# A change to a kernel

A Trainium2 kernel in raw Bass. Each change is traced through the code before it is run; then its result is given, and at the end why.

## The inputs

From the reference program:

~~~python
kernel_name = 'mk_conv_attn_hybrid_d2_conv_nhwc128_8b78d5'
~~~

The reference program's inputs, by name, type and shape:

~~~text
x: float32 [4, 32, 128, 128]
L0_conv_key_w: float32 [1, 16, 16, 9, 2]
L0_conv_key_skip_w: float32 [1, 16]
L0_conv_key_skip_b: float32 [16]
L0_conv_query_w: float32 [1, 16, 16, 9, 2]
L0_conv_query_skip_w: float32 [1, 16]
L0_conv_query_skip_b: float32 [16]
L0_conv_value_w: float32 [1, 16, 16, 9, 2]
L0_conv_value_skip_w: float32 [1, 16]
L0_conv_value_skip_b: float32 [16]
L0_conv_proj_w: float32 [16, 1, 32, 17, 2]
L0_conv_proj_skip_w: float32 [16, 1]
L0_conv_proj_skip_b: float32 [1]
L0_conv_norm1_g: float32 [1]
L0_conv_norm1_b: float32 [1]
L0_conv_attn_norm_g: float32 [1]
L0_conv_attn_norm_b: float32 [1]
L0_conv_norm2_g: float32 [1]
L0_conv_norm2_b: float32 [1]
L0_conv_mixer_w1: float32 [1, 1, 32, 17, 2]
L0_conv_mixer_skip_w1: float32 [1, 1]
L0_conv_mixer_skip_b1: float32 [1]
L0_conv_mixer_norm_g1: float32 [1]
L0_conv_mixer_norm_b1: float32 [1]
L0_conv_mixer_w2: float32 [1, 1, 32, 17, 2]
L0_conv_mixer_skip_w2: float32 [1, 1]
L0_conv_mixer_skip_b2: float32 [1]
L0_conv_mixer_norm_g2: float32 [1]
L0_conv_mixer_norm_b2: float32 [1]
L0_conv_mixer_out_g: float32 [1]
L0_conv_mixer_out_b: float32 [1]
L1_attn_rotation_params: float32 [16384]
L1_attn_entangle_params: float32 [16384]
L1_attn_Wq: float32 [128, 128]
L1_attn_Wk: float32 [128, 128]
L1_attn_Wv: float32 [128, 128]
L1_ffn_router_w: float32 [128, 8]
L1_ffn_router_b: float32 [8]
L1_ffn_expert_w: float32 [8, 128, 128]
L1_ffn_expert_b: float32 [8, 128]
~~~

## The kernel

This version passes the check below. Parts that the changes do not touch are left out, as marked.

~~~python
from contextlib import ExitStack
import numpy as np
import concourse.bass as bass
from concourse import mybir
F32 = mybir.dt.float32
F32R = mybir.dt.float32r
F16 = mybir.dt.float16
ALU = mybir.AluOpType
ACT = mybir.ActivationFunctionType
AX = mybir.AxisListType
P = 128
NB, NT, NH, NW = 4, 32, 128, 128
NI = NB * NT
# ... lines 14 to 17 left out
FM = 2 * K17
# ... lines 19 to 27 left out
NG = NI // GRP
UN = 4
TRIPLES = (NI + 2) // 3
# ... lines 31 to 38 left out
EXPERTS = 8
# ... lines 40 to 44 left out
def tables():
    n = np.arange(P)[:, None]
    k = np.arange(K33)[None, :]
    dft = np.concatenate([np.cos(2 * np.pi * n * k / P), np.sin(2 * np.pi * n * k / P)], 1) / P
    dft[:, K33] = 0.0
    k = np.arange(K17)[:, None]
    idft = np.zeros((P, P))
    idft[:K17] = np.cos(2 * np.pi * k * n.T / P)
    idft[K17:FM] = np.sin(2 * np.pi * k * n.T / P)
    twice = np.where(np.arange(P) % K17 > 0, 2.0, 1.0)[:, None]
    batch = np.kron(np.eye(NB), np.ones((NT, NT))) / NT
    low = np.zeros((ROWS, K17))
# ... lines 57 to 59 left out
    low[0, 0] = 1
    few = np.zeros((P, 5))
# ... lines 62 to 64 left out
    few[36:39, 2:5] = 64 * np.eye(3)
    assert low.sum() == 2 * 136 + 1 and (low[0:8, 1:9] == 2).all() and (low[18:26, 1:9] == 2).all()
    var = np.zeros((2, K17, 2, K17))
    var[:, 1:, :, 1:] = 1
    var[0, 0, :, 1:] = 2
    var[:, 1:, 0, 0] = 0.5
    tie = np.arange(EXPERTS)[None, :] < np.arange(EXPERTS)[:, None]
    axis = np.full(P, P ** -0.5)
    axis[P - 1] -= 1.0
    house = np.eye(P) - 2.0 / (axis @ axis) * np.outer(axis, axis)
    house[:, P - 1] = 0.0
    pick = np.zeros((P, 2))
    pick[P - 1, 0] = 1.0
    def on_all(a):
        return np.broadcast_to(a.reshape(1, -1), (P, a.size))
# ... lines 80 to 86 stand in the diff
    for name, a in parts:
        where[name] = (at, at + a.shape[1])
        at += a.shape[1]
    return np.concatenate([a for _, a in parts], 1).astype(np.float32), where
class Names(dict):
    def __getattr__(self, name):
        return self[name]
# ... lines 94 to 103 left out
        self.before, self.per = self.n, per
# ... lines 105 to 115 left out
def semaphores(nc, held, stage, names):
    made = {n: nc.alloc_semaphore(f"{stage}_{n}") for n in names.split()}
    held.extend(made.values())
    return Names(made)
def memory(nc, ctx, where):
    m = Views()
    def sb(scope, name, shape, dtype=F32):
        return scope.enter_context(nc.sbuf_tensor(name, shape, dtype))
    m.b = sb(ctx, "images_b", [P, NI, NW])
    keep = sb(ctx, "keep", [P, where['pick'][1]])
    m.keep = keep
    m.ident = keep[:, 0:P]
    m.tie = keep[:, slice(*where['tie'])].rearrange("p (i j) -> p i j", i=EXPERTS)
    m.house = keep[:, slice(*where['house'])]
    m.pick = keep[:, slice(*where['pick'])]
# ... lines 131 to 139 left out
    m.st = shared[:, 0:6 * NI].rearrange("p (t s) -> p t s", s=6)
    with ExitStack() as l0:
        m.a = sb(l0, "images_a", [P, NI, NW])
        c0 = where['dft'][0]
        m.tab = sb(l0, "table", [P, where['var'][1] - c0])
        def tab(name, rows=P):
            lo, hi = where[name]
# ... lines 147 to 153 stand in the diff
        m.feat = pair[:, 0, :].rearrange("p (x y) -> p x y", x=FM)
        m.coef = pair[:, 1, :].rearrange("p (x y) -> p x y", x=FM)
        mixw = sb(l0, "mixer_weights", [P, 2 * NM])
        m.mixw = mixw[:, :].rearrange("p (r k c) -> p r k c", r=ROWS, c=2)
        m.feat0 = mixw[:, :].rearrange("p (x y) -> p x y", x=FM)
        f = sb(l0, "features", [P, FQ * FQ])
        m.ft = f[:, :].rearrange("p (x y) -> p x y", x=FQ)
        m.half17H, m.half17L = (f[:, P * K17 * i:P * K17 * (i + 1)].bitcast(F16).rearrange("p (t x) -> p t x", t=P)
                                for i in (0, 1))
# ... lines 163 to 170 stand in the diff
        m.modesT = r[:, 0:1280].rearrange("p (k c t) -> p k c t", k=5, c=2)
        m.wT = r[:, 1280:1920].rearrange("p (k c h) -> p k c h", k=5, c=2)
        m.stat = r[:, 0:768].rearrange("p (t s) -> p t s", t=P)
        m.aff = r[:, 768:768 + 8 * P].rearrange("p (k t) -> p k t", k=8)
        m.halfH = sb(l0, "half_inverse_high", [P, 2, GRP * NW], F16)[0:3 * FM]
# ... lines 176 to 182 stand in the diff
        m.norms = [norms[:, 32 * i:32 * i + 32] for i in range(5)]
        m.rstd, m.back = m.norms[3], m.norms[4]
        dfts = sb(l0, "transform_pair", [P, 2, FQ], F16)
        m.dftH, m.dftL = dfts[:, 0, :], dfts[:, 1, :]
        m.dft17P = dfts[:, :, :].rearrange("p c (s k) -> p c s k", s=2)[:, :, :, 0:K17]
        m.ust = shared[:, :].rearrange("p (s t w) -> p s t w", s=2, t=GRP)
# ... lines 189 to 192 left out
    m.three = m.threes.rearrange("p (j h) -> p j h", j=3)[0:3 * FM]
    m.square = m.a[:, :, :].rearrange("p a b -> p (a b)")[:, 0:FM * FM]
    m.spreadc, m.shift, m.row8 = m.turned[:, 1408:1536], m.turned[:, 1536:1664], m.turned[0:1, 1664:1792]
    m.slots = b[:, 8448:8448 + SLOTS * GRP * NW].rearrange("p (s t w) -> p s t w", s=SLOTS, t=GRP)
    m.h33H = b[:, 8448:8448 + P * K33].bitcast(F16).rearrange("p (t x) -> p t x", t=P)
    m.h33L = m.spare[:, 0:P * K33].bitcast(F16).rearrange("p (t x) -> p t x", t=P)
# ... lines 199 to 225 left out
    m.fk = sb(late, "token_factors", [P, 4, NI])
    m.fac = m.fk
    m.w8H = sb(late, "expert_weights_high", [P, EXPERTS * D + 2 * EXPERTS], F16)[:, :]
    m.w8L = sb(late, "expert_weights_low", [P, EXPERTS * D], F16)[:, :]
# ... lines 230 to 232 left out
    with ExitStack() as l1:
        m.vH = sb(l1, "tokens_high", [P, 2, KT, D], F16)
        m.vL = sb(l1, "tokens_low", [P, 2, KT, D], F16)
        m.kH = sb(l1, "keys_high", [P, 2, SEQ], F16)
        m.kL = sb(l1, "keys_low", [P, 2, SEQ], F16)
        m.qH = sb(l1, "queries_high", [P, 2, QW], F16)
        m.qL = sb(l1, "queries_low", [P, 2, QW], F16)
        m.inner = sb(l1, "inner", [P, 2, QW])
        m.wt = sb(l1, "weights", [P, 2, QW])
        m.wH = sb(l1, "weights_high", [P, DEEP, QW], F16)
        m.wL = sb(l1, "weights_low", [P, DEEP, QW], F16)
        m.oS = sb(l1, "sums", [P, QW])
        m.oH = sb(l1, "sums_high", [P, QW], F16)
        m.oL = sb(l1, "sums_low", [P, QW], F16)
        m.centred = sb(l1, "centred", [P, 2, 4, D])
        m.mapH = sb(l1, "maps_high", [P, 2 * D], F16)
        m.mapL = sb(l1, "maps_low", [P, 2 * D], F16)
        m.gH = sb(l1, "form_high", [P, D], F16)
        m.gL = sb(l1, "form_low", [P, D], F16)
        m.wvH = sb(l1, "value_map_high", [P, D + 2], F16)
        m.wvL = sb(l1, "value_map_low", [P, D + 2], F16)
        m.identH = sb(l1, "identity_half", [P, P], F16)
# ... lines 255 to 261 left out
        weights = sb(l1, "maps_and_expert_weights", [P, 18 * D])
        m.raw = weights[:, 0:5 * D].rearrange("p (k d) -> p k d", k=5)
        m.rawT = weights[:, 5 * D:10 * D].rearrange("p (k d) -> p k d", k=5)
        m.both = weights[:, 10 * D:13 * D]
        m.housed = weights[:, 13 * D:16 * D]
        m.housedT = weights[:, 16 * D:18 * D]
        m.w8 = weights[:, 0:EXPERTS * D + EXPERTS]
        m.bias = weights[:, EXPERTS * D + EXPERTS:2 * (EXPERTS * D + EXPERTS)]
# ... lines 270 to 273 left out
    with ExitStack() as l2:
        m.lnH = sb(l2, "normed_high", [P, RING, GRP, P], F16)
        m.lnL = sb(l2, "normed_low", [P, RING, GRP, P], F16)
# ... lines 277 to 279 left out
        m.gate = sb(l2, "gates", [P, NI, EXPERTS])
# ... lines 281 to 284 left out
        m.one = sb(l2, "scaled_sum", [P, 2, D])
# ... lines 286 to 288 left out
def stage_tokens(nc, held, m, ins, const):
    s = semaphores(nc, held, "tokens", "dft tables x0 x1 x2 x3 weights cleared scalars v sums averaged added rooted split "
                                       "first copied spread picked fixed high low second evicted wready wturned wcopied")
# ... lines 292 to 295 left out
    cols = ins['x'].rearrange("b t h w -> h (b t) w")
# ... lines 297 to 302 left out
    inside, mean, var, rstd, _ = m.norms
    wide = m.wide
    ready, shift = wide[:, 0:P], wide[:, P:2 * P]
# ... lines 306 to 309 left out
    with nc.Block() as block:
        @block.sync
        def _(sp):
            for g in range(NG):
                if g >= SLOTS:
                    sp.wait_ge(s.first, g - SLOTS + 1)
                sp.dma_start(m.slots[:, g % SLOTS], cols[:, g * GRP:g * GRP + GRP, :]).then_inc(slot[g % SLOTS], 16)
# ... lines 317 to 320 left out
        def _(pool):
            pool.memset(m.feat, 0.0).then_inc(s.cleared, 1)
            pool.wait_ge(s.dft, 16)
            pool.tensor_scalar(m.scaled, m.dft, 128.0, None, ALU.mult).then_inc(s.split, 1)
            pool.wait_ge(s.split, 1)
            pool.tensor_copy(m.dftH, m.scaled).then_inc(s.split, 1)
            pool.wait_ge(s.split, 2)
            pool.tensor_tensor(m.dftL, m.scaled, m.dftH, ALU.subtract).then_inc(s.split, 1)
            pool.memset(m.turned, 0.0)
            pool.memset(m.unity, 1.0)
            pool.wait_ge(s.tables, 48)
            pool.tensor_copy(m.rowsH, m.three).then_inc(s.split, 1)
# ... lines 333 to 339 stand in the diff
            def scalar(i):
                src = ins[SCALARS[i]]
                if len(src.shape) == 2:
                    src = src.rearrange("a b -> (a b)")
                act.dma_start(m.sc[:, i:i + 1], src.partition_broadcast(P)).then_inc(s.scalars, 16)
            def conv(i):
                n = convs[i]
                w = ins[f'L0_conv_{n}_skip_w'].rearrange("a b -> (a b)")
                act.dma_start(m.skips[:, 16 * i:16 * i + 16], w.partition_broadcast(P)).then_inc(s.scalars, 16)
                if n == 'proj':
                    w = ins['L0_conv_proj_w'][:, 0]
                    act.dma_start(m.wraw[48:64, 0:16], w[:, 0:16]).then_inc(s.weights, 16)
                    act.dma_start(m.wraw[48:64, K17 + 1:ROWS], w[:, 31:15:-1]).then_inc(s.weights, 16)
# ... lines 353 to 356 left out
                act.dma_start(m.wraw[16 * i:16 * i + 16, 0:8, 0:9], w[:, 0:8]).then_inc(s.weights, 16)
                act.dma_start(m.wraw[16 * i:16 * i + 16, K17 + 1:K17 + 9, 0:9], w[:, 15:7:-1]).then_inc(s.weights, 16)
            act.dma_start(m.dft, const[:, nt:nt + FQ]).then_inc(s.dft, 16)
            act.dma_start(m.keep[:, :], const[:, 0:nt]).then_inc(s.tables, 16)
            act.dma_start(m.tab[:, FQ:], const[:, nt + FQ:nt + m.tab.shape[1]]).then_inc(s.tables, 16)
            act.dma_start(m.threes, const[:, nt + m.tab.shape[1]:]).then_inc(s.tables, 16)
            act.wait_ge(s.cleared, 1)
            act.wait_ge(s.dft, 16)
            act.activation(m.col[:, 12:13], m.dft[:, 0:1], ACT.Sqrt)
            with nc.allow_non_contiguous_dma(reason="skip weights and biases, a few numbers"):
                for g in range(NG):
                    act.wait_ge(s.first, g + 1)
                    act.copy(m.half33[:, g * GRP:g * GRP + GRP, :],
                             m.ps[g % 4][:, 0:GRP * FQ].rearrange("p (t x) -> p t x", t=GRP)).then_inc(s.copied, 1)
# ... lines 371 to 374 left out
                    if g == 29:
                        act.wait_ge(s.added, 1)
                        act.activation(rstd, var, ACT.Sqrt).then_inc(s.rooted, 1)
# ... lines 378 to 389 left out
            act.wait_ge(s.added, 2)
# ... lines 391 to 397 left out
            act.wait_ge(s.weights, 16 * 8)
            act.wait_ge(s.scalars, 16 * (len(SCALARS) + 7))
        @block.tensor
        def _(pe):
            pe.wait_ge(s.dft, 16)
            for g in range(NG):
                pe.wait_ge(slot[g % SLOTS], 16 * (g // SLOTS + 1))
                reached(pe, s.copied, g - 3)
                for j in range(GRP):
                    mm = pe.matmul(m.ps[g % 4][:, j * FQ:j * FQ + FQ], m.slots[:, g % SLOTS, j, :], m.dft,
                                   start=True, stop=True)
                mm.then_inc(s.first, 1)
                if g == 26:
                    pe.wait_ge(s.tables, 48)
                    pe.wait_ge(s.sums, 1)
                    pe.matmul(m.ps[4][:, 0:32], m.batch, total, start=True, stop=True).then_inc(s.averaged, 1)
                if g == 28:
                    pe.wait_ge(s.sums, 2)
                    pe.matmul(m.ps[5][:, 0:32], m.batch, var, start=True, stop=True).then_inc(s.averaged, 1)
            pe.wait_ge(s.spread, 1)
            pe.matmul(m.ps[6][:, 0:NB], ready, m.ident[:, 0:P:NT], start=True, stop=True)
            pe.matmul(m.ps[6][:, NB:2 * NB], shift, m.ident[:, 0:P:NT], start=True, stop=True).then_inc(s.picked, 1)
            pe.wait_ge(s.split, 7)
            pe.wait_ge(s.wready, 1)
            pe.wait_ge(s.copied, NG)
# ... lines 423 to 444 left out
        def _(vec):
            c = Chain(vec, s.v)
            pairs = gs.rearrange("p q g (e k) -> p g q e k", e=2)
            for q in range(4):
# ... lines 449 to 451 left out
                if q == 1:
                    vec.wait_ge(s.weights, 16 * 8)
                    vec.wait_ge(s.split, 7)
# ... lines 455 to 468 left out
            vec.tensor_scalar(var, m.ps[5][:, 0:32], EPS, None, ALU.add).then_inc(s.added, 1)
# ... lines 470 to 481 left out
            vec.wait_ge(s.copied, NG)
# ... lines 483 to 502 left out
            vec.scalar_tensor_tensor(out=m.col[:, 3:4], in0=m.col[:, 6:7], scalar=1.0 / PIX, in1=m.col[:, 3:4],
                                     op0=ALU.mult, op1=ALU.add).then_inc(s.added, 1)
# ... lines 505 to 526 left out
    c.step(vec.scalar_tensor_tensor(out=im[:, 0:K17], in0=sc, scalar=-1.0, in1=cs, op0=ALU.mult, op1=ALU.subtract))
def effective_weights(vec, c, m, work):
# ... lines 529 to 542 left out
    for cpt, half in ((0, wre), (1, wim)):
        vec.tensor_copy(m.fewW[:, cpt, 0:36].rearrange("p (j i) -> p j i", j=4), over(half[:, 0:9, 0], 1, 4))
        vec.tensor_copy(m.fewW[:, cpt, 36:FEW], half[:, 0, 0:1].to_broadcast([64, 3]))
        pick = m.lowW[:, cpt].rearrange("p (a r k) -> p a r k", a=2, r=8)
        vec.tensor_copy(pick[:, 0], half[:, 0:8, 1:9])
        vec.tensor_copy(pick[:, 1], half[:, 18:26, 1:9])
def stage_modes(nc, held, m):
    s = semaphores(nc, held, "modes", "v modes weights high turned copied gram")
# ... lines 551 to 554 left out
    with nc.Block() as block:
        @block.vector
        def _(vec):
# ... lines 558 to 586 left out
            for part in (0, 1):
                v = m.modes[:, part].rearrange("p (r k) -> p r k", r=ROWS)
                pick = m.lowX[:, part].rearrange("p (a r k) -> p a r k", a=2, r=8)
# ... lines 590 to 655 left out
        def _(pe):
# ... lines 657 to 669 left out
            for k in range(HC):
                pe.wait_ge(s.copied, k // 4 + 1)
# ... lines 672 to 674 left out
        def _(act):
            for r, cs in enumerate(hbanks):
                act.wait_ge(s.turned, r + 1)
                act.copy(m.gramT[:, cs[0]:cs[-1] + 1, :].rearrange("p c t -> p (c t)"),
                         m.ps[r % NBK][:, 0:P * len(cs)]).then_inc(s.copied, 1)
            n = len(hbanks)
            for u, rows in enumerate((P, FEW)):
                act.wait_ge(s.turned, n + u + 1)
                act.copy(m.modesT[0:rows, u].rearrange("p c t -> p (c t)"), m.ps[(n + u) % NBK][0:rows, 0:2 * P])\
                    .then_inc(s.copied, 1)
# ... lines 685 to 692 left out
def stage_scores(nc, held, m):
    s = semaphores(nc, held, "scores", "v p0 p1 p2 p3 p4 done sub exp cleared mixed mixc")
    w = weight_views(m)
    ready = [s.p0, s.p1, s.p2, s.p3, s.p4]
    left = [(0, 0), (1, 1), (0, 1), (2, 0)]
    with nc.Block() as block:
# ... lines 699 to 702 left out
        def _(vec):
            c = Chain(vec, s.v)
            for j in (0, 1):
                x, a = operands(j)
                vec.tensor_tensor(m.prod[:, j], x, a, ALU.mult).then_inc(ready[j], 1)
            vec.tensor_tensor(m.few[0:FEW], over(m.modesT[0:FEW, 1, 0, :], 1, HEADS), over(m.aS[0:FEW], 2, P), ALU.mult)\
                .then_inc(ready[4], 1)
            x, a = operands(2, SPLIT)
            vec.tensor_tensor(m.prod[:, 2, SPLIT:], x, a, ALU.mult).then_inc(ready[2], 1)
# ... lines 712 to 722 left out
            vec.wait_ge(s.cleared, 2)
# ... lines 724 to 740 left out
        def _(pool):
            pool.wait_ge(s.done, 1)
            pool.memset(m.probT, 0.0).then_inc(s.cleared, 1)
            pool.memset(m.mixT, 0.0).then_inc(s.cleared, 1)
        @block.scalar
        def _(act):
            for h in range(SPLIT):
                ins = act.activation(m.prod[:, 2, h, :], m.modesT[:, 0, 1, :], ACT.Copy, scale=m.aA[:, 0, h:h + 1])
            ins.then_inc(ready[2], 1)
            for h in range(HEADS):
                ins = act.activation(m.prod[:, 3, h, :], m.modesT[:, 0, 0, :], ACT.Copy, scale=m.aA[:, 2, h:h + 1])
            ins.then_inc(ready[3], 1)
# ... lines 753 to 756 left out
        def _(pe):
            for j in (0, 1, 4, 2, 3):
                pe.wait_ge(ready[j], 2 if j == 2 else 1)
# ... lines 760 to 769 left out
def stage_mix(nc, held, m, mix):
    s = semaphores(nc, held, "mix", "v mixed added stored xm odd used scaled summed free reduced turned copied low kept summed_up offset")
# ... lines 772 to 776 left out
    with nc.Block() as block:
        @block.tensor
        def _(pe):
# ... lines 780 to 801 left out
            for k, (m0, n) in enumerate(MT):
                pe.wait_ge(s.reduced, k + 1)
                if k == 0:
                    pe.wait_ge(s.used, len(steps))
# ... lines 806 to 811 left out
        def _(act):
# ... lines 813 to 815 left out
            for i, (k, q) in enumerate(steps):
# ... lines 817 to 823 left out
                for j in range(2 * i, min(2 * i + 2, NCH)):
# ... lines 825 to 827 left out
                    act.activation(m.a[:, :, 4 * j:4 * j + 4], m.ps[6 + j % 2].rearrange("p (h w) -> p h w", w=4), ACT.Identity,
                                   scale=m.rstd[:, j:j + 1], bias=m.norms[0][:, j:j + 1]).then_inc(s.added, 1)
            for k, (m0, n) in enumerate(MT):
                act.wait_ge(s.turned, k + 1)
                src = m.ps[k % 3][:, 0:2 * P].rearrange("p (c n) -> p c n", c=2)[:, :, 0:n]
                act.copy(m.modes[:, :, m0:m0 + n], src).then_inc(s.copied, 1)
        @block.sync
        def _(sp):
            for q in range(4):
                sp.wait_ge(s.added, NCH)
# ... lines 838 to 840 left out
        def _(vec):
# ... lines 842 to 849 left out
            for i, (k, q) in enumerate(steps):
# ... lines 851 to 853 left out
                for j, part, u in ((1, 1, w.ui), (0, 0, w.ur), (2, 0, w.ui)):
                    src = m.ps[2 * (i % 3) + part][0:n, :].rearrange("p (h t) -> p h t", h=4)
                    ins = vec.tensor_tensor(m.zprod[i % 4][0:n, j], src, over(u[0:n, k, 4 * q:4 * q + 4], 2, P), ALU.mult)
                    if j == 1:
                        ins.then_inc(s.odd, 1)
                ins.then_inc(s.used, 1)
# ... lines 860 to 863 left out
            vec.wait_ge(s.copied, len(MT))
            form_coefficients(vec, m, m.modes[:, 0], m.modes[:, 1])
        @block.gpsimd
        def _(pool):
            for i, (k, q) in enumerate(steps):
                n = MT[k][1]
                pool.wait_ge(s.used, i + 1)
# ... lines 871 to 884 left out
    return vec.scalar_tensor_tensor(out=g[:, 0, :, 1], in0=ip, scalar=-1.0, in1=im_, op0=ALU.mult, op1=ALU.subtract)
COEF_BANKS = [list(range(i, min(FM, i + 4))) for i in range(0, FM, 4)]
# ... lines 887 to 896 left out
def group(images, g):
    return images[:, bass.ds(g * GRP, GRP), :]
def banked(m, bank):
    return m.ps[bank][:, :].rearrange("p (t w) -> p t w", t=GRP)
def image_sets():
    return [(q, j, [g for g in range(4 * q, min(4 * q + 4, TRIPLES)) if 3 * g + j < NI])
# ... lines 903 to 909 stand in the diff
    gain = {'proj': m.col[:, 26:27], 'mix1': m.col[:, 28:29], 'mix2': m.col[:, 21:22]}[kind]
    def images(store, b):
        q, j, gs = sets[b]
        return store[:, 12 * q + j:12 * q + j + 3 * len(gs) - 2:3, :]
    def width(b):
        return len(sets[b][2])
    def spread(flat, n):
        return flat[:, 0:n * NW].rearrange("p (t w) -> p t w", t=n)
    def turned(r):
        n = len(COEF_BANKS[r])
        return m.ps[2 + r % 6][0:FM, 0:n * P].rearrange("p (t x) -> p t x", x=n)
    def first_mixer(pool):
        scratch = m.ft.rearrange("p x y -> p (x y)")
        zr, zi, t1, t2, wide = (scratch[:, NM * k:NM * k + (NM if k < 4 else 2 * NM)] for k in range(5))
        half = scratch[:, 0:FM * FM].rearrange("p (x y) -> p x y", x=FM)
        n = 0
        def then(e):
            nonlocal n
            n += 1
            e.then_inc(s.algebra, 1)
            pool.wait_ge(s.algebra, n)
        pool.memset(m.mixw, 0.0).then_inc(s.cleared, 1)
# ... lines 932 to 944 left out
        pool.wait_ge(s.weights, 32)
# ... lines 946 to 962 left out
        then(pool.tensor_tensor(wide, m.coef.rearrange("p x y -> p (x y)"), m.var, ALU.mult))
    with nc.Block() as block:
        @block.sync
        def _(sp):
            if kind == 'proj':
                mix_img = mix.rearrange("t h w -> h t w")
                for q in range(QUADS):
                    if q >= 4:
                        sp.wait_ge(s.used, 3 * (q - 3))
                    t = slice(12 * q, min(NI, 12 * q + 12))
                    sp.dma_start(m.b[:, t, :], mix_img[:, t, :]).then_inc(arrived[q % 4], 16)
                    if q == 3:
                        sp.wait_ge(s.cleared, 1)
                        load_mixer(sp, m, ins, 1, s.weights)
            if kind == 'mix1':
                x_img = ins['x'].rearrange("b t h w -> h (b t) w")
                for q in range(QUADS):
                    t = slice(12 * q, min(NI, 12 * q + 12))
                    if q >= 4:
                        sp.wait_ge(arrived[q % 4], 16 * (q // 4))
                    sp.dma_start(m.a[:, t, :], x_img[:, t, :]).then_inc(arrived[q % 4], 16)
                load_mixer(sp, m, ins, 2, s.weights)
                sp.wait_ge(s.weights, 32)
        @block.gpsimd
        def _(pool):
            if kind == 'proj':
                first_mixer(pool)
            if kind == 'mix1':
                for b in range(len(sets)):
                    q = sets[b][0]
                    pool.wait_ge(arrived[q % 4], 16 * (q // 4 + 1))
                    pool.wait_ge(s.affine, b + 1)
                    pool.tensor_tensor(images(m.b, b), images(m.b, b), images(m.a, b), ALU.add).then_inc(s.added, 1)
                    pool.wait_ge(s.added, b + 1)
                    pool.wait_ge(s.ready, b + 1)
                    pool.tensor_copy(images(m.a, b), m.ust[:, b % 2, 0:width(b)]).then_inc(s.saved, 1)
            if kind == 'mix2':
                for b in range(len(sets)):
                    pool.wait_ge(s.lin, b + 1)
                    pool.tensor_tensor(images(m.b, b), images(m.b, b), images(m.a, b), ALU.add).then_inc(s.partly, 1)
        @block.tensor
        def _(pe):
            def first(q):
                if q == 0:
                    pe.wait_ge(s.high, len(COEF_BANKS))
                    pe.wait_ge(s.low, len(COEF_BANKS))
                if q >= 2:
                    pe.wait_ge(s.blow, q - 1)
# ... lines 1011 to 1020 stand in the diff
                if j == 0:
                    pe.wait_ge(s.blow, q + 1)
                if b >= 4:
                    pe.wait_ge(s.used, b - 3)
                out = m.ps[2 + b % 4][:, 0:len(gs) * NW]
                part = slice(0, len(gs) * NW)
                pe.matmul(out, m.rowsH[:, j, :], m.halfH[:, q % 2, part], start=True, stop=False)
                pe.matmul(out, m.rowsL[:, j, :], m.halfH[:, q % 2, part], start=False, stop=False)
                pe.matmul(out, m.rowsH[:, j, :], m.halfL[:, q % 2, part], start=False, stop=True).then_inc(s.rows, 1)
            def forward(b):
                pe.wait_ge(s.ready, b + 1)
                if b >= 2:
                    pe.wait_ge(s.halved, b - 1)
                for i in range(width(b)):
                    mm = pe.matmul(m.ps[6 + b % 2][:, i * FM:i * FM + FM], m.ust[:, b % 2, i, :], m.dft17,
                                   start=True, stop=True)
                mm.then_inc(s.forward, 1)
# ... lines 1038 to 1040 left out
            for r, xs in enumerate(COEF_BANKS):
# ... lines 1042 to 1044 left out
                for i, xf in enumerate(xs):
                    mm = pe.transpose(turned(r)[:, :, i], m.coef[:, xf, :], m.ident)
# ... lines 1047 to 1049 left out
            for b in range(len(sets)):
                second(b)
                if kind == 'mix1' and b >= 2:
                    forward(b - 2)
# ... lines 1054 to 1056 left out
            if kind == 'mix1':
                forward(len(sets) - 2)
                forward(len(sets) - 1)
        @block.scalar
        def _(act):
            def half(q):
                act.wait_ge(s.first, q + 1)
                if q >= 2:
                    act.wait_ge(s.rows, 3 * (q - 1))
                whole = min(4, (NI - 12 * q) // 3) * NW
                e = act.copy(m.halfH[:, q % 2, 0:whole], m.ps[q % 2][0:3 * FM, 0:whole])
                if q == QUADS - 1:
                    e = act.copy(m.halfH[0:2 * FM, q % 2, whole:whole + NW], m.ps[q % 2][0:2 * FM, whole:whole + NW])
                e.then_inc(s.bhigh, 1)
            def copied(b):
                act.wait_ge(s.forward, b + 1)
                n = width(b)
                act.activation(images(m.half17H, b), m.ps[6 + b % 2][:, 0:n * FM].rearrange("p (t x) -> p t x", t=n),
                               ACT.Copy, scale=8.0).then_inc(s.copied, 1)
            def affine(b):
                q, j, gs = sets[b]
                store, k = (m.b, 0) if kind == 'mix1' else (m.a, 6)
                for i in range(len(gs)):
                    img = 12 * q + j + 3 * i
                    e = act.activation(store[:, img, :], store[:, img, :], ACT.Identity, scale=m.aff[:, k, img:img + 1],
                                       bias=m.aff[:, k + 1, img:img + 1])
                e.then_inc(s.affine if kind == 'mix1' else s.lin, 1)
            if kind == 'proj':
# ... lines 1085 to 1090 stand in the diff
                act.activation(m.coefH[:, :, xs[0]:xs[0] + n], turned(r), ACT.Copy, scale=up[0:FM] if kind == 'proj' else 1.0).then_inc(s.high, 1)
            half(0)
            half(1)
            if kind == 'mix2':
                affine(0)
                affine(1)
            for b in range(len(sets)):
                if kind == 'mix2' and b + 2 < len(sets):
                    affine(b + 2)
                if kind == 'mix1':
                    act.wait_ge(s.used, b + 1)
                    if b >= 2:
                        act.wait_ge(s.forward, b - 1)
                        act.wait_ge(s.saved, b - 1)
                        act.wait_ge(s.gstat, b - 1)
                    act.activation(m.ust[:, b % 2, 0:width(b)], spread(m.tmp[:, b % 2], width(b)), ACT.Gelu).then_inc(s.ready, 1)
                    affine(b)
                    if b >= 2:
                        copied(b - 2)
# ... lines 1110 to 1112 left out
            if kind == 'mix1':
                copied(len(sets) - 2)
                copied(len(sets) - 1)
        @block.vector
        def _(vec):
            c = Chain(vec, s.v)
            def half(q):
                vec.wait_ge(s.bhigh, q + 1)
                whole = min(4, (NI - 12 * q) // 3) * NW
                e = vec.tensor_tensor(m.halfL[:, q % 2, 0:whole], m.ps[q % 2][0:3 * FM, 0:whole], m.halfH[:, q % 2, 0:whole],
                                      ALU.subtract)
                if q == QUADS - 1:
                    tail = slice(whole, whole + NW)
                    e = vec.tensor_tensor(m.halfL[0:2 * FM, q % 2, tail], m.ps[q % 2][0:2 * FM, tail],
                                          m.halfH[0:2 * FM, q % 2, tail], ALU.subtract)
                e.then_inc(s.blow, 1)
            def linear(b):
                if b >= 2:
                    vec.wait_ge(s.ready, b - 1)
# ... lines 1132 to 1136 left out
                e.then_inc(s.lin, 1)
            def statistics(b):
                vec.wait_ge(s.used, b + 1)
# ... lines 1140 to 1143 left out
            def gelu_statistics(b):
                vec.wait_ge(s.ready, b + 1)
# ... lines 1146 to 1149 left out
                e.then_inc(s.gstat, 1)
            def halved(b):
                vec.wait_ge(s.copied, b + 1)
                n = width(b)
                y = m.ps[6 + b % 2][:, 0:n * FM].rearrange("p (t x) -> p t x", t=n)
                vec.scalar_tensor_tensor(out=images(m.half17L, b), in0=y, scalar=8.0, in1=images(m.half17H, b),
                                         op0=ALU.mult, op1=ALU.subtract).then_inc(s.halved, 1)
            def combine(b):
                vec.wait_ge(s.rows, b + 1)
# ... lines 1159 to 1163 left out
                        vec.wait_ge(arrived[q % 4], 16 * (q // 4 + 1))
                    x = images(m.b, b)
                elif kind == 'mix1':
                    vec.wait_ge(s.lin, b + 1)
                    x = spread(m.tmp[:, b % 2], n)
                else:
# ... lines 1170 to 1175 stand in the diff
                vec.wait_ge(s.total, 1)
                vec.tensor_scalar(m.col[:, 27:28], m.ps[0][:, 0:1], 2.0 ** -18, 1e-30, ALU.mult, ALU.add).then_inc(s.scaled, 1)
                vec.wait_ge(s.rooted, 1)
                vec.reciprocal(up, down).then_inc(s.scaled, 1)
                vec.wait_ge(s.scaled, 2)
            for r, xs in enumerate(COEF_BANKS):
                vec.wait_ge(s.high, r + 1)
                n = len(xs)
                dst, high = (t[:, :, xs[0]:xs[0] + n] for t in (m.coefL, m.coefH))
                vec.scalar_tensor_tensor(out=dst, in0=turned(r), scalar=up[0:FM] if kind == 'proj' else 1.0, in1=high,
# ... lines 1186 to 1190 left out
            for b in range(len(sets)):
# ... lines 1192 to 1196 left out
                if kind == 'mix1' and b >= 3:
                    halved(b - 3)
# ... lines 1199 to 1202 left out
            if kind == 'mix1':
                for b in range(len(sets) - 3, len(sets)):
                    halved(b)
def stage_factors(nc, held, m):
    s = semaphores(nc, held, "factors", "v ones sums summed added rooted row column scale")
    half = m.spare[:, 128:2176]
    ones, total, mean, var = m.spare[:, 0:P], half[:, 0:128], half[:, 128:256], half[:, 256:384]
    root, root2, t = half[:, 384:512], half[:, 512:640], half[:, 640:768]
    dev = half[:, 768:1024].rearrange("p (t k) -> p t k", k=2)
    bi2, prod = half[:, 1024:1152], m.spare[:, 2432:2432 + FM * FM]
    sc1, bi1, a2, b2, sa, sb = (m.aff[:, i, :] for i in range(6))
# ... lines 1214 to 1218 left out
    with nc.Block() as block:
# ... lines 1220 to 1228 left out
        def _(act):
            act.wait_ge(s.added, 1)
            act.activation(root, root, ACT.Sqrt).then_inc(s.rooted, 1)
            act.wait_ge(s.added, 2)
# ... lines 1233 to 1236 left out
        def _(vec):
# ... lines 1238 to 1256 left out
            vec.tensor_scalar(root, var, EPS, None, ALU.add).then_inc(s.added, 1)
# ... lines 1258 to 1262 left out
            vec.tensor_scalar(t, t, EPS, None, ALU.add).then_inc(s.added, 1)
# ... lines 1264 to 1287 left out
def stage_mixer(nc, held, m):
    s = semaphores(nc, held, "mixer", "v ones second evicted sums summed added rooted spread rows")
# ... lines 1290 to 1293 left out
    total, mean, t, var = (m.coef.rearrange("p x y -> p (x y)")[:, P * i:P * i + P] for i in range(4))
# ... lines 1295 to 1302 left out
    with nc.Block() as block:
        @block.tensor
        def _(pe):
# ... lines 1306 to 1318 left out
            pe.matmul(m.ps[7][:, 0:2 * P], ones, diag.rearrange("p c t -> p (c t)"), start=True, stop=True).then_inc(s.rows, 1)
        @block.scalar
        def _(act):
# ... lines 1322 to 1325 left out
            act.wait_ge(s.added, 1)
            act.activation(root2, root2, ACT.Sqrt).then_inc(s.rooted, 1)
            act.wait_ge(s.added, 2)
            act.activation(root, root, ACT.Sqrt).then_inc(s.rooted, 1)
        @block.vector
        def _(vec):
# ... lines 1332 to 1364 left out
            vec.tensor_scalar(root2, var2, EPS, None, ALU.add).then_inc(s.added, 1)
# ... lines 1366 to 1379 left out
            vec.tensor_scalar(root, vm, 0.0, EPS, ALU.max, ALU.add).then_inc(s.added, 1)
# ... lines 1381 to 1390 left out
            vec.tensor_scalar(diag[:, 1], m.ident, con, None, ALU.mult).then_inc(s.spread, 1)
# ... lines 1392 to 1394 left out
            vec.wait_ge(s.rows, 1)
# ... lines 1396 to 1404 left out
    c.step(vec.scalar_tensor_tensor(out=dev, in0=q, scalar=1.0 / D, in1=dev, op0=ALU.mult, op1=ALU.add))
# ... lines 1406 to 1420 left out
    c.step(vec.scalar_tensor_tensor(out=dev, in0=q, scalar=1.0 / D, in1=dev, op0=ALU.mult, op1=ALU.add))
# ... lines 1422 to 1424 left out
    c.step(vec.scalar_tensor_tensor(out=mean, in0=t, scalar=-TILT, in1=mean, op0=ALU.mult, op1=ALU.add))
# ... lines 1426 to 1428 left out
    vec.scalar_tensor_tensor(out=m.fac[:, 2, part], in0=m.fac[:, 0, part], scalar=-1.0, in1=m.fac[:, 1, part],
                             op0=ALU.mult, op1=ALU.mult).then_inc(factor, 1)
def stage_maps(nc, held, m, ins):
# ... lines 1432 to 1434 left out
    raw, rawT, both, housed, housedT = m.raw, m.rawT, m.both, m.housed, m.housedT
    size, root, fs = m.size, m.root, m.fs
    with nc.Block() as block:
# ... lines 1438 to 1445 left out
        def _(pe):
# ... lines 1447 to 1455 left out
            pe.matmul(m.ps[3][:, 0:3 * D], m.house, both[:, :], start=True, stop=True).then_inc(s.housed, 1)
# ... lines 1457 to 1556 left out
def stage_attention(nc, held, m, ins, f):
    s = semaphores(nc, held, "attn", "scored inner outer high low valued left_a left_b split prepared pool_v turned "
# ... lines 1559 to 1563 left out
    EC = EXPERTS * D
# ... lines 1565 to 1578 left out
    with nc.Block() as block:
        @block.tensor
        def _(pe):
# ... lines 1582 to 1631 left out
            def norms(n):
                pe.wait_ge(s.reduced, 4 * (n + 1))
                bank = begin(pe, ('norms', n))
                pe.transpose(bank[0:PERQ, 0:P], m.sumqk[:, n % 4, 0, :], m.ident).then_inc(full[use['norms', n][0]], 1)
# ... lines 1636 to 1643 left out
            def result(c, j):
                pe.wait_ge(s.split, 2 * c + 1 + (j > 0))
# ... lines 1646 to 1651 left out
            def weights(i):
# ... lines 1653 to 1665 left out
                mm.then_inc(full[use['weights', i][0]], 1)
# ... lines 1667 to 1672 left out
            def logit_next(t):
                pe.wait_ge(f.low, t + 1)
                for j in range(GRP):
                    at = (t * GRP + j) * 2 * EXPERTS
                    part, cols = m.ps[2][:, at:at + 2 * EXPERTS], slice(EC, EC + 2 * EXPERTS)
# ... lines 1678 to 1725 left out
            pe.wait_ge(f.weights, 2)
# ... lines 1727 to 1731 left out
        def _(act):
# ... lines 1733 to 1739 left out
            def leave(c):
                act.wait_ge(s.valued, KT * (c + 1))
                if c:
                    act.wait_ge(s.split, 2 * c)
# ... lines 1744 to 1777 left out
            act.activation(m.fac[:, 1, 0:NI - PERQ], m.fac[:, 1, 0:NI - PERQ], ACT.Sqrt).then_inc(f.rooted, 1)
# ... lines 1779 to 1793 left out
        def _(vec):
# ... lines 1795 to 1834 left out
            def leave(c):
                vec.wait_ge(s.valued, KT * (c + 1))
                if c:
                    vec.wait_ge(s.split, 2 * c)
# ... lines 1839 to 1859 left out
            def weights(i):
# ... lines 1861 to 1870 left out
                vec.sem_inc(free[use['weights', i][0]], 1)
# ... lines 1872 to 1883 left out
            def split_weights(i):
                if i == 0:
# ... lines 1886 to 1888 left out
                    vec.scalar_tensor_tensor(out=m.w8H[:, EC + EXPERTS:], in0=m.w8[:, EC:], scalar=up,
                                             in1=m.w8H[:, EC:EC + EXPERTS], op0=ALU.mult, op1=ALU.subtract)\
                        .then_inc(f.weights, 1)
                else:
# ... lines 1893 to 1895 left out
                    if i == 2:
                        e.then_inc(f.weights, 1)
# ... lines 1898 to 1901 left out
            cols, img = slice(0, D - 1), slice(4, 8)
# ... lines 1903 to 1906 left out
            vec.tensor_tensor(m.vL[:, 0, img, cols], u, m.vH[:, 0, img, cols], ALU.subtract).then_inc(s.prepared_v, 1)
# ... lines 1908 to 2001 left out
        def _(pool):
# ... lines 2003 to 2008 left out
            def prepare(n, i):
# ... lines 2010 to 2013 left out
                cols = slice(0, D - 1)
# ... lines 2015 to 2025 left out
            def split(c, i):
# ... lines 2027 to 2033 left out
                else:
                    pool.tensor_tensor(m.oL[:, part], m.oS[:, part], m.oH[:, part], ALU.subtract).then_inc(s.split, 1)
# ... lines 2036 to 2041 left out
            pool.memset(m.bias, 0.0).then_inc(f.cleared, 1)
# ... lines 2043 to 2056 left out
        def _(sp):
            for c in range(CHUNKS):
# ... lines 2059 to 2064 left out
                if c == 2:
                    with nc.allow_non_contiguous_dma(reason="weights of the experts, once"):
# ... lines 2067 to 2069 left out
                        sp.wait_ge(f.cleared, 1)
# ... lines 2071 to 2076 left out
def batch_plan():
    first = [sum(BATCHES[:k]) for k in range(len(BATCHES))]
    prep, pieces, exps = {}, {}, {}
    for k in range(1, len(BATCHES)):
        at, slots = first[k - 1] * GRP, BATCHES[k - 1] * GRP
        parts = min(7, slots // 5)
# ... lines 2083 to 2089 left out
def gate_algebra(vec, c, m, s, k, first):
# ... lines 2091 to 2097 left out
    vec.scalar_tensor_tensor(out=logit, in0=wide[:, :, 1], scalar=down, in1=logit, op0=ALU.mult, op1=ALU.add)\
        .then_inc(s.copied, 1)
    vec.wait_ge(s.copied, k + 1)
# ... lines 2101 to 2110 left out
    c.step(vec.scalar_tensor_tensor(out=gate, in0=cnt, scalar=1.5, in1=ex, op0=ALU.is_lt, op1=ALU.mult))
# ... lines 2112 to 2116 left out
def ffn_semaphores(nc, held):
    return semaphores(nc, held, "ffn", "loaded cleared biased v factor rooted weights ones normed turned high low logits "
                      "shifted exp copied gates squared floored tile_d tile_a chain scaled halved paired result "
                      "stored0 stored1")
def stage_ffn(nc, held, m, out, s):
# ... lines 2122 to 2131 left out
    with nc.Block() as block:
# ... lines 2133 to 2140 left out
        def _(pe):
# ... lines 2142 to 2147 left out
            def logit(t):
# ... lines 2149 to 2152 left out
                for j in range(GRP):
                    at = ((t - first[k]) * GRP + j) * 2 * EXPERTS
                    part, cols = m.ps[6][:, at:at + 2 * EXPERTS], slice(EXPERTS * D, EXPERTS * D + 2 * EXPERTS)
# ... lines 2156 to 2159 left out
            def expert(n):
                t, j = divmod(n, GRP)
                pe.wait_ge(s.low, t + 1)
                for h, bank in ((0, m.ps[DBANK[n % 3]]), (1, m.ps[ABANK[n % 2]])):
# ... lines 2164 to 2167 left out
                    cols = slice(512 * h, 512 * h + 512)
# ... lines 2169 to 2179 left out
        def _(act):
# ... lines 2181 to 2197 left out
            def scaled(n):
                act.wait_ge(s.tile_a, n + 1)
                act.wait_ge(s.gates, batch_of[n // GRP] + 1)
                if n >= 3:
                    act.wait_ge(s.halved, n - 2)
# ... lines 2203 to 2217 left out
        def _(vec):
# ... lines 2219 to 2238 left out
            for n in range(NI + 1):
                if n in pieces:
                    k, parts = pieces[n]
# ... lines 2242 to 2255 left out
        def _(pool):
            for n in range(NI + 2):
                if n < NI:
# ... lines 2259 to 2261 left out
                    pool.tensor_tensor(m.half[:, n % 2], m.pb[:, n % 3, 0:2], m.pb[:, n % 3, 2:4], ALU.add).then_inc(s.halved, 1)
                if 0 <= n - 1 < NI:
                    v = n - 1
                    pool.wait_ge(s.halved, v + 1)
# ... lines 2266 to 2308 left out
def kernel(**inputs):
# ... lines 2310 to 2313 left out
    for name in NAMES:
        a = np.ascontiguousarray(inputs[name])
        arrays[f"in_{name}"] = a
        ins[name] = nc.dram_tensor(f"in_{name}", a.shape, mybir.dt.from_np(a.dtype), kind="ExternalInput").ap()
# ... lines 2318 to 2324 left out
~~~

## The check

Each version is built for the chip and then run in the instruction-level simulator with its race detector on. The run must end, and the outputs must be finite and agree with the reference within bounds. A version can fail by a data race, a semaphore race, a deadlock, NaN or inf, wrong values, a read of memory that it has not written, or a refusal by the build. The simulator fills memory that was never written with NaN and refuses most reads of bytes that still belong to an earlier tile.

## Change 1, to the kernel above

~~~diff
--- before.py
+++ after.py
@@ -80,7 +80,9 @@
     three = np.zeros((P, 3, P))
     for j in range(3):
         three[FM * j:FM * j + FM, j] = idft[:FM]
-    parts = [('ident', np.eye(P)), ('tie', on_all(tie)), ('house', house), ('pick', pick), ('dft', dft), ('rows', idft), ('cols', idft * twice),
+    twofold = np.zeros((P, P))
+    twofold[:FM] = twofold[64:64 + FM] = (idft * twice)[:FM]
+    parts = [('ident', np.eye(P)), ('tie', on_all(tie)), ('house', house), ('pick', pick), ('dft', dft), ('rows', idft), ('cols', twofold),
              ('batch', batch), ('low', few), ('var', on_all(var)),
              ('three', three.reshape(P, 3 * P))]
     at, where = 0, {}
@@ -147,7 +149,7 @@
             return m.tab[0:rows, lo - c0:hi - c0]
         m.dft = tab('dft')
         m.dft17 = m.dft.rearrange("p (s k) -> p s k", s=2)[:, :, 0:K17]
-        m.rows, m.cols, m.batch, m.low, m.var = tab('rows', FM), tab('cols', FM), tab('batch'), tab('low'), tab('var')
+        m.rows, m.cols, m.batch, m.low, m.var = tab('rows', FM), tab('cols', 64 + FM), tab('batch'), tab('low'), tab('var')
         pair = sb(l0, "pair", [P, 2, 2 * NM])
         m.wraw = pair[0:64, 0, :].rearrange("p (r k c) -> p r k c", r=ROWS, c=2)
         m.weff = pair[0:64, 1, :].rearrange("p (c m) -> p c m", c=2)
@@ -163,8 +165,8 @@
         g = sb(l0, "spare", [P, HC * P])
         m.spare = g[:, :]
         m.gramT = g[:, :].rearrange("p (c t) -> p c t", c=HC)
-        m.coefH, m.coefL = (g[0:FM, 2 * NI * FM // 4 * i:2 * NI * FM // 4 * (i + 1)].bitcast(F16)
-                            .rearrange("p (t x) -> p t x", t=NI) for i in (0, 1))
+        m.coefW = g[:, 0:NI * FM // 2].bitcast(F16).rearrange("p (t x) -> p t x", t=NI)
+        m.coefH, m.coefL = m.coefW[0:FM], m.coefW[64:64 + FM]
         m.modes = sb(l0, "modes", [P, 2, NM])
         r = sb(l0, "transposed", [P, 1920])
         m.turned = r[:, :]
@@ -176,7 +178,7 @@
         m.halfL = sb(l0, "half_inverse_low", [P, 2, GRP * NW], F16)[0:3 * FM]
         m.rowsH = sb(l0, "rows_high", [P, 3, P], F16)[0:3 * FM]
         m.rowsL = sb(l0, "rows_low", [P, 3, P], F16)[0:3 * FM]
-        m.colsH = sb(l0, "cols_high", [P, P], F16)[0:FM]
+        m.colsH = sb(l0, "cols_high", [P, P], F16)[0:64 + FM]
         m.colsL = sb(l0, "cols_low", [P, P], F16)[0:FM]
         m.unity = sb(l0, "unity", [P, P])[:, :]
         norms = sb(l0, "norms", [P, 160])
@@ -333,7 +335,7 @@
             pool.tensor_copy(m.colsH, m.cols).then_inc(s.split, 1)
             pool.wait_ge(s.split, 5)
             pool.tensor_tensor(m.rowsL, m.three, m.rowsH, ALU.subtract).then_inc(s.split, 1)
-            pool.tensor_tensor(m.colsL, m.cols, m.colsH, ALU.subtract).then_inc(s.split, 1)
+            pool.tensor_tensor(m.colsL, m.cols[0:FM], m.colsH[0:FM], ALU.subtract).then_inc(s.split, 1)
             pool.wait_ge(s.split, 7)
         @block.scalar
         def _(act):
@@ -903,7 +905,7 @@
             for q in range(QUADS) for j in range(3)]
 def stage_inverse(nc, held, m, kind, mix=None, ins=None):
     s = semaphores(nc, held, "inverse_" + kind, "in0 in1 in2 in3 v sized rooted total scaled turned high low first bhigh "
-                   "blow rows used lin ready saved forward copied halved weights cleared algebra affine added gstat partly")
+                   "blank blow rows used lin ready saved forward copied halved weights cleared algebra affine added gstat partly")
     arrived = [s.in0, s.in1, s.in2, s.in3]
     sets = image_sets()
     up, down = m.col[:, 25:26], m.col[:, 26:27]
@@ -1011,10 +1013,9 @@
                 for i, g in enumerate(range(4 * q, min(4 * q + 4, TRIPLES))):
                     n = min(3, NI - 3 * g)
                     part = m.ps[q % 2][0:n * FM, i * NW:i * NW + NW]
-                    ch, cl = (c[:, 3 * g:3 * g + n, :].rearrange("p t x -> p (t x)") for c in (m.coefH, m.coefL))
-                    pe.matmul(part, ch, m.colsH, start=True, stop=False)
-                    pe.matmul(part, ch, m.colsL, start=False, stop=False)
-                    mm = pe.matmul(part, cl, m.colsH, start=False, stop=True)
+                    ch, both = (c[:, 3 * g:3 * g + n, :].rearrange("p t x -> p (t x)") for c in (m.coefH, m.coefW[0:64 + FM]))
+                    pe.matmul(part, both, m.colsH, start=True, stop=False)
+                    mm = pe.matmul(part, ch, m.colsL, start=False, stop=True)
                 mm.then_inc(s.first, 1)
             def second(b):
                 q, j, gs = sets[b]
@@ -1085,6 +1086,7 @@
                 act.wait_ge(s.scaled, 1)
                 act.activation(down, m.col[:, 27:28], ACT.Sqrt).then_inc(s.rooted, 1)
                 act.wait_ge(s.scaled, 2)
+            act.wait_ge(s.blank, 1)
             for r, xs in enumerate(COEF_BANKS):
                 act.wait_ge(s.turned, r + 1)
                 n = len(xs)
@@ -1170,6 +1172,7 @@
                     vec.wait_ge(s.partly, b + 1)
                     x = images(m.b, b)
                 vec.scalar_tensor_tensor(out=x, in0=y, scalar=gain, in1=x, op0=ALU.mult, op1=ALU.add).then_inc(s.used, 1)
+            vec.memset(m.coefW[32:64], 0.0).then_inc(s.blank, 1)
             if kind == 'proj':
                 g = m.coef.rearrange("p x y -> p (x y)")
                 vec.tensor_tensor_reduce(m.square, g, g, 1.0, 0.0, ALU.mult, ALU.add, m.col[:, 24:25]).then_inc(s.sized, 1)
~~~

### Trace

1. The hunks in order.
 - Tables: `cols` becomes `twofold`, [128,128], holding the first 34 rows of `idft * twice` at rows 0-33 and again at 64-97.
 - `m.cols` view: 34 to 98 partitions.
 - `m.coefW` is a [128, 128, 34] fp16 view of `spare`; `coefH` is its partitions 0-33, `coefL` its partitions 64-97.
 - `colsH` view: 34 to 98 partitions.
 - `colsL` subtraction reads `[0:FM]` of both inputs.
 - Semaphore `blank` is added to the inverse stage.
 - PE `first(q)`: three matmuls become two, in banks 0 and 1.
 - ScalarE: a wait on `blank` before the coefficient copies.
 - VectorE: a memset of `coefW[32:64]` that increments `blank`.

2. Constants. `dft` has 2*K33 columns with K33 = 33, so FQ = 66; K17 = 17 and FM = 34. NI = 128. `TRIPLES` = 130 // 3 = 43, so the last triple is g = 42 with n = 2. Each quad covers up to 12 images, so q runs 0-10.

3. Table. `twofold[:FM] = twofold[64:64 + FM] = (idft * twice)[:FM]` assigns [34,128] to two row ranges, 0-33 and 64-97, and 64 + 34 = 98 ≤ 128. Rows 34-63 and 98-127 are 0. The part still has 128 columns, so every `where` offset stays. The old rows past 34 were zero as well, because `idft` fills only `[:FM]`.

4. `colsH` bytes. The allocation is already `[P, P]` F16, so a view of 98 partitions adds no space. `pool.tensor_copy(m.colsH, m.cols)` now covers 98 partitions on both sides. Is `m.cols` loaded there? The DMA into `m.tab[:, FQ:]` covers all 128 partitions, and the pool has passed `pool.wait_ge(s.tables, 48)`, the full count of three DMAs. Rows 34-63 of `colsH` are therefore written zeros.

5. `colsL`. Output is 34 partitions, inputs `m.cols[0:FM]` and `m.colsH[0:FM]` are 34 each, so shapes agree. The read of `colsH` stands after `pool.wait_ge(s.split, 5)`: three increments from the dft split, then `rowsH` and `colsH`, make 5. Increment counts are unchanged, and the final 7 still holds.

6. `coefW` range. `NI * FM // 2` = 2176 fp32 columns, which bitcast to 4352 fp16 = 128 * 34. The old `coefH` used `2 * NI * FM // 4` = 2176 as well, so its bytes are the same. `coefL` moves from columns 2176-4351 at partitions 0-33 to columns 0-2175 at partitions 64-97. Do H and L overlap? No, the partitions are disjoint.

7. Other tenants of `spare`. `h33L` belongs to the forward transforms, `gramT` to the modes, and `stage_factors` keeps `ones`, `total` and so on there inside its own Block. Each printed stage opens its own `with nc.Block()`. In the inverse, `first_mixer` takes its scratch from `m.ft`, not `spare`. The definition of `m.tmp` is left out. A full-partition tenant of these columns would already have collided with `coefH` in the passing kernel; only one living above partition 33 alone could be newly hit, and no printed line shows one.

8. The gap, partitions 34-63. The first matmul contracts over 98 partitions, so stale fp16 patterns there could be NaN, and NaN times the zero in `colsH` would still be NaN. Who writes them? `vec.memset(m.coefW[32:64], 0.0)` covers 32-63, every t and x. With `coefH` on 0-33 and `coefL` on 64-97, all of 0-97 is covered. `COEF_BANKS` goes over x = 0..33 (nine banks, the last with two), each for all 128 images.

9. The overlap at partitions 32 and 33. The memset must land before the copies of `coefH`. ScalarE executes `act.wait_ge(s.blank, 1)` before the first `act.activation(m.coefH[...])`, and the increment hangs on the memset itself, so it fires on completion. That closes the write-after-write. The later VectorE writes go to 64-97 and touch none of those bytes.

10. Does PE see the memset? At q = 0 it waits on `s.high` ≥ 9 and `s.low` ≥ 9. The first `high` increment follows the `blank` wait, so the memset is ordered before PE through ScalarE. Every `coefL` write is ordered by `low`; its increment sits in a left-out line, but the wait on it is unchanged.

11. Could `blank` hang? On VectorE the memset is the first instruction of the block body after the function definitions, with no wait before it. For `proj`, ScalarE waits on `scaled` steps first, and VectorE reaches those without needing anything from `blank`. One increment against one wait for 1 is not ambiguous. The semaphore is fresh in each of `proj`, `mix1` and `mix2`.

12. Operand legality of the low half. `scalar_tensor_tensor` takes `turned(r)` from PSUM partitions 0-33, `high` and `up[0:FM]` from SBUF partition 0, and writes from partition 64. Is the shift 0 to 64 allowed? The Trainium skill's VectorE page tracks input start quadrant R and output start quadrant W separately, and its hang condition concerns two SBUF tensor inputs in different quadrants. Here the only SBUF tensor input and the pointer scalar both start in quadrant 0. Starts 0, 32 and 64 are quadrant boundaries, and 64 + 34 fits. The memset has 32 partitions from 32.

13. Matmul shapes. g = 0: `both` is [98, 102], moving `colsH` [98, 128], output `ps[0][0:102, 0:128]`; then `ch` [34, 102] with `colsL` [34, 128], same output. Contraction counts match in each. Middle, q = 5, i = 2: g = 22, images 66-68, bank 1, columns 256-383. Last: q = 10, g = 42, images 126-127, output partitions 0-67, columns 256-383.

14. Values. The first matmul gives H·colsH + 0 + L·colsH, since rows 64-97 of `colsH` repeat rows 0-33; the second adds H·colsL. These are the same three products as before, with fp32 accumulation.

15. Accumulation flags. `start=True` now stands on `both`, `start=False` on `ch`. The next i's start clears the bank's bits, but the preceding i's group is already finished, and only bits are cleared. The two matmuls of a group have contraction 98 and 34, both from row 0. Could these count as different row tiles in one bank? The skill's TensorE page has matmuls starting and ending in program order, and both use row group 0, so they are not disjoint row tiles. The `first` increment stays on the last matmul of the quad, and the `blow` wait guarding bank reuse is untouched.

16. Weighing. No fault follows from the printed lines. The riskiest new access is the PE read of `coefW` partitions 34-63; the memset with `act.wait_ge(s.blank, 1)` and PE's `s.high` wait close it. What remains is an unseen user of `m.cols` at 34 partitions, or an unseen tenant of `spare`. The version is expected to pass.

Verdict before the run: it passes the check (chance of passing: 87 in 100).

### Result

The version passed the check. It also gave the right result on a Trainium2 chip.

## Why change 1 passed

A near version failed with a data race:

~~~text
RaceCondition: Serialization hazard (Pool instruction with Q7 core 0 writing SBUF partitions 32-47 then Pool instruction with Q7 core 2 writing SBUF partitions 32-47): the earlier instruction is Pool instruction #60 and engine Pool is only synchronized with Pool instructions through #59 when the current instruction issues; two Q7 cores both reading, or both writing, the same 16 SBUF partitions at the same time can corrupt data and hang the Pool engine (seen on trn2 hardware). Make the Pool engine wait for the earlier instruction's completion before it issues the current one.
Earlier instruction:
[cut]
~~~

From that version to this one:

~~~diff
--- before.py
+++ after.py
@@ -988,5 +988,4 @@
         @block.gpsimd
         def _(pool):
-            pool.memset(m.coefW[32:64, 0:NI // 2], 0.0).then_inc(s.blank, 1)
             if kind == 'proj':
                 first_mixer(pool)
@@ -1088,5 +1087,5 @@
                 act.activation(down, m.col[:, 27:28], ACT.Sqrt).then_inc(s.rooted, 1)
                 act.wait_ge(s.scaled, 2)
-            act.wait_ge(s.blank, 2)
+            act.wait_ge(s.blank, 1)
             for r, xs in enumerate(COEF_BANKS):
                 act.wait_ge(s.turned, r + 1)
@@ -1174,5 +1173,5 @@
                     x = images(m.b, b)
                 vec.scalar_tensor_tensor(out=x, in0=y, scalar=gain, in1=x, op0=ALU.mult, op1=ALU.add).then_inc(s.used, 1)
-            vec.memset(m.coefW[32:64, NI // 2:], 0.0).then_inc(s.blank, 1)
+            vec.memset(m.coefW[32:64], 0.0).then_inc(s.blank, 1)
             if kind == 'proj':
                 g = m.coef.rearrange("p x y -> p (x y)")
~~~

The merged matmul contracts `m.coefW[0:64 + FM]`, so partitions 34-63, which no coefficient copy writes, must hold finite numbers against the zero rows of `twofold`. `vec.memset(m.coefW[32:64], 0.0).then_inc(s.blank, 1)` writes them. `act.wait_ge(s.blank, 1)` puts it before the `coefH` copies, which share partitions 32-33, and PE's wait on `s.high` carries the order on to the matmul.

The engine chosen for that clear matters too. The near version let Pool clear half, in `pool.memset(m.coefW[32:64, 0:NI // 2], 0.0)`. The rule comes from the message: two Q7 cores both writing the same 16 partitions need Pool to wait for the earlier instruction. Cores count from the operand's start partition, so this memset, starting at 32, puts core 0 on partitions 32-47. A following Pool write starting at 0 puts core 2 there. The likely second instruction is `pool.memset(m.mixw, 0.0)` in `first_mixer`: it comes next for `proj`, no wait stands between, and `mixw` spans all partitions. The two touch different bytes; sharing the partitions suffices. The near version's wait for `blank` 2 stood only on ScalarE and did not hold Pool. Here VectorE clears the whole gap, so Pool has no such write.

The trace in hindsight. The forecast was right. Steps 8 to 10 decided it: the gap is written, ordered before `coefH` at partitions 32-33, and ordered before PE. 

The trace never asked why VectorE rather than Pool does the clear, so it did not name the hazard that stopped the near version; for the passing version nothing was missed, since Pool no longer clears it. Step 7 rested partly on the left-out definition of `m.tmp`, and step 16 kept unseen users of `m.cols` and `spare` as doubts. The check and the correct chip result settle those for this case, along with step 12's write starting at partition 64 and step 15's 98- and 34-row matmuls in one bank.

To carry over. When a padded contraction needs a gap cleared, check that the clear precedes both the overlapping writes and the matmul; if Pool does it from a nonzero start partition, check that a wait by Pool itself or an explicit drain of Pool stands between it and the next Pool instruction in which a different Q7 core writes those partitions.
